# A change to a kernel

A Trainium2 kernel in raw Bass. Each change is traced through the code before it is run; then its result is given, and at the end why.

## The inputs

From the reference program:

~~~python
kernel_name = 'mk_decoder_preln_d2_seqx_r4_66af73'
~~~

The reference program's inputs, by name, type and shape:

~~~text
x: float32 [4, 512, 256]
ctx_1024: float32 [4, 512, 256]
L0_attn_W_attn: float32 [768, 256]
L0_attn_b_attn: float32 [768]
L0_attn_W_proj: float32 [256, 256]
L0_attn_b_proj: float32 [256]
L0_ffn_router_w: float32 [8, 256]
L0_ffn_experts_bias: float32 [8]
L0_ffn_w1: float32 [8, 256, 512]
L0_ffn_w3: float32 [8, 256, 512]
L0_ffn_w2: float32 [8, 512, 256]
L0_ffn_sw1: float32 [1, 256, 512]
L0_ffn_sw3: float32 [1, 256, 512]
L0_ffn_sw2: float32 [1, 512, 256]
L1_attn_W_qkv: float32 [768, 256]
L1_attn_b_qkv: float32 [768]
L1_attn_W_out: float32 [256, 256]
L1_attn_b_out: float32 [256]
L1_xattn_Wq: float32 [256, 256]
L1_xattn_bq: float32 [256]
L1_xattn_Wkv: float32 [256, 512]
L1_xattn_bkv: float32 [512]
L1_xattn_Wo: float32 [256, 256]
L1_xattn_bo: float32 [256]
L1_ffn_gate_w: float32 [8, 256]
L1_ffn_w1: float32 [8, 1024, 256]
L1_ffn_w2: float32 [8, 256, 1024]
L1_ffn_w3: float32 [8, 1024, 256]
~~~

## The kernel

This version passes the check below. Parts that the changes do not touch are left out, as marked.

~~~python
from contextlib import ExitStack
from itertools import accumulate
import numpy as np
import concourse.bass as bass
from concourse import mybir
F32 = mybir.dt.float32
F32R = mybir.dt.float32r
BF16 = mybir.dt.bfloat16
I32 = mybir.dt.int32
U32 = mybir.dt.uint32
ALU = mybir.AluOpType
ACT = mybir.ActivationFunctionType
AX = mybir.AxisListType
P = 128
B, T, D = 4, 512, 256
NT = T // P
CC = D // P
H, HD = 16, 16
GH = 4
NG = H // GH
# ... lines 21 to 24 left out
class Steps:
    def __init__(self, sem, per):
        self.sem, self.per = sem, per
    def begin(self, eng):
        eng.sem_inc(self.sem, self.per)
    def count(self, b, step):
        return (b + 1) * self.per + step + 1
    def wait(self, eng, b, step):
        eng.wait_ge(self.sem, self.count(b, step))
# ... lines 34 to 45 left out
        self.sem, self.base = sem, [0, *accumulate(pers)]
    def wait(self, eng, b, step):
        value = self.base[b] + step + 1 if b >= 0 else 0
        if value > 0:
            eng.wait_ge(self.sem, value)
# ... lines 51 to 55 left out
def attention_slot(kinds, b, g):
    cross = kinds[b] == "cross"
    nxt = b + 1 if b + 1 < len(kinds) else None
    last = (b, g - 1) if g else (b - 1, NG - 1)
# ... lines 60 to 156 left out
def attention(nc, tag, x, const, stages):
# ... lines 158 to 166 left out
    with ExitStack() as ctx:
        def sb(name, shape, dt=F32):
            return ctx.enter_context(nc.sbuf_tensor(f"{tag}_sb_{name}", shape, dt))
        def ps(name, shape, dt=F32):
            return ctx.enter_context(nc.psum_tensor(f"{tag}_{name}", shape, dt))
        def sem(name):
            sems.append(nc.alloc_semaphore(name=f"{tag}_{name}"))
            return sems[-1]
# ... lines 175 to 194 left out
        hi = sb("hi", [P, 4, T], F32R)
        lo = sb("lo", [P, 4, T], F32R)
# ... lines 197 to 214 left out
        if causal:
            halves, before, span = sb("halves", [P, 3, 2, P]), sb("before", [P, P]), sb("span", [P, BLK])
# ... lines 217 to 309 left out
        def _(sp):
            def weights(n):
# ... lines 312 to 432 left out
        def _(dve):
# ... lines 434 to 491 left out
            def row_max(b, g, j):
# ... lines 493 to 496 left out
                last = (qt + 1) * P if causal else T
# ... lines 498 to 538 left out
        def _(act):
            def prep(b, use, _):
                if use < 2:
                    m_ready.wait(act, b, use)
                    act.activation(xnT[:, use, :], product(b, use), ACT.Copy).then_inc(m_act.sem, 1)
# ... lines 544 to 552 left out
                elif causal:
# ... lines 554 to 557 left out
                    act.activation(hi[:, i, :], qk[:, i, :], ACT.Copy).then_inc(hi_done.sem, 1)
            def negate_rows(b, g, _):
                row_ready.wait(act, b, g)
                act.activation(mT[:, g, :], m_ps[0:GH, :], ACT.Copy, scale=-1.0).then_inc(row_read.sem, 1)
# ... lines 562 to 589 left out
            def copy_o(b, g, _):
                if kinds[b] != "cross":
                    pv_done.wait(act, b, NT * g + NT - 1)
                    o_turned.wait(act, b, g - 1)
                    act.activation(o[:, :], o_ps[:, :], ACT.Copy).then_inc(o_copied.sem, 1)
                elif g % 2:
                    pv_done.wait(act, b, NT * g + NT - 1)
                    out_ready.wait(act, b, g - 2)
                    act.activation(ox[:, :], o_ps[:, :], ACT.Copy).then_inc(ox_copied.sem, 1)
            def copy_back(b, g, _):
# ... lines 600 to 602 left out
                act.activation(oT[:, :], m_ps[:, :], ACT.Copy).then_inc(oT_copied.sem, 1)
            run({"PREP": prep, "S": exps, "O": copy_o, "M": negate_rows, "N": copy_back, "STACK": first_stack})
        @block.tensor
        def _(pe):
            m_reader = [None]
            def take_m(steps, b, step):
                if m_reader[0]:
                    last, lb, lstep = m_reader[0]
                    last.wait(pe, lb, lstep)
                m_reader[0] = (steps, b, step)
            def prep(b, use, _):
# ... lines 614 to 626 left out
                elif use < 6:
# ... lines 628 to 633 left out
                    if cross and i == 1:
                        pe.wait_ge(ctx_in, (b % B + 1) * 16)
# ... lines 636 to 639 left out
                else:
                    src = ctxT if cross else xnT
                    for t in (2 * (use - 6), 2 * (use - 6) + 1):
                        cols = at[:, (t % 2) * D:(t % 2 + 1) * D]
# ... lines 644 to 649 left out
            def scores_by_query(b, g, j):
# ... lines 651 to 655 left out
                last = (qt + 1) * P if causal else T
# ... lines 657 to 700 left out
            def probs_v(b, g, kt):
# ... lines 702 to 707 left out
                first, last = kt == 0, kt == NT - 1
                if cross:
                    first, last = first and g % 2 == 0, last and g % 2 == 1
# ... lines 711 to 745 left out
def load_constants(nc, ctx, x, inputs):
    const = {}
    def sb(name, shape, dt=F32):
        const[name] = ctx.enter_context(nc.sbuf_tensor(f"const_{name}", shape, dt))
# ... lines 750 to 756 stand in the diff
    for name in ("ident_b", "mask_q", "mask_k"):
        sb(name, [P, 2, P], BF16)
# ... lines 759 to 761 left out
        const[name] = ctx.enter_context(nc.semaphore(name))
    const["x_back"] = [ctx.enter_context(nc.semaphore(f"x_back{b}")) for b in range(B)]
    const["out_stored"] = ctx.enter_context(nc.semaphore("out_stored"))
    made = ctx.enter_context(nc.semaphore("const_made"))
    with nc.Block() as block:
        @block.sync
        def _(sp):
            sp.dma_start(x[:, 0:NT, :], inputs["x"][0].rearrange("(t p) d -> p t d", p=P)).then_inc(const["x0_in"], 16)
            sp.dma_start(ident[:, :], inputs["ident"]).then_inc(const["ident_in"], 16)
# ... lines 771 to 778 left out
def geglu(nc, tag, x, const, w):
    with ExitStack() as ctx:
        def sb(name, shape, dt=F32):
            return ctx.enter_context(nc.sbuf_tensor(f"{tag}_sb_{name}", shape, dt))
# ... lines 783 to 786 left out
        FC = T // P
# ... lines 788 to 798 left out
        g_ps = ps("g_ps", [P, FC, T])
        y_ps = ps("y_ps", [P, 2, 2, D])
# ... lines 801 to 807 left out
        g_ready = steps("g_ready", FC)
        g_gelu = steps("g_gelu", FC)
        h_done = steps("h_done", FC)
# ... lines 811 to 830 left out
        def _(sp):
            def context_in(b):
                wait_all(sp, (g_ready, b - 1, FC - 1))
# ... lines 834 to 844 left out
        def _(dve):
            for s in (ln_stats, xn_done, t_read, h_done, x_added):
                s.begin(dve)
            def gate(b):
                for f in range(FC):
                    g_gelu.wait(dve, b, f)
                    y_ready.wait(dve, b - 1, 1)
                    dve.tensor_tensor(h[:, f, :], g_ps[:, f, :], gelu[:, f, :], ALU.mult).then_inc(h_done.sem, 1)
            def add(b, j):
                y_ready.wait(dve, b, j)
                xs = x[:, bass.ds(b * NT + 2 * j, 2), :]
                dve.tensor_tensor(xs, y_ps[:, j, :, :], xs, ALU.add).then_inc(x_added.sem, 1)
            def transposed(b):
                for c in range(CC):
                    t_ready.wait(dve, b, c)
                    g_ready.wait(dve, b - 1, FC - 1)
# ... lines 861 to 865 left out
        def _(act):
            g_gelu.begin(act)
            def gate(b):
                for f in range(FC):
                    g_ready.wait(act, b, f)
                    h_done.wait(act, b - 1, f)
                    act.activation(gelu[:, f, :], g_ps[:, f, :], ACT.Gelu_apprx_tanh).then_inc(g_gelu.sem, 1)
            run(act, {"G": gate})
        @block.tensor
        def _(pe):
            for s in (t_ready, g_ready, y_ready):
                s.begin(pe)
            def transpose(b):
                xn_done.wait(pe, b, NT - 1)
                for c in range(CC):
                    t_read.wait(pe, b - 1, c)
                    for t in range(NT):
                        ins = pe.transpose(t_ps[:, c, t * P:(t + 1) * P], xn[:, t, c * P:(c + 1) * P],
                                           const["ident"][:, :])
                    ins.then_inc(t_ready.sem, 1)
            def hidden(b):
                pe.wait_ge(ctxT_in, (b + 1) * 16)
                t_read.wait(pe, b, CC - 1)
                for f in range(FC):
                    h_done.wait(pe, b - 1, f)
# ... lines 891 to 893 left out
                    ins.then_inc(g_ready.sem, 1)
            def output(b, j):
                if j == 0:
                    pe.wait_ge(ctxN_in, (b + 1) * 16)
                    h_done.wait(pe, b, FC - 1)
# ... lines 899 to 906 left out
def inverse_deviation(pool, b, mv, rstd, const, ln_stats, ln_rstd, xn_done):
    ln_stats.wait(pool, b, 2 * NT - 1)
    xn_done.wait(pool, b - 1, NT - 1)
    pool.tensor_tensor(rstd[:, 0, :], mv[:, :, 1], const["eps"][:, :], ALU.add).then_inc(ln_rstd.sem, 1)
    ln_rstd.wait(pool, b, 0)
    pool.tensor_tensor(rstd[:, 1, :], rstd[:, 0, :], const["minus_half"][:, :], ALU.pow).then_inc(ln_rstd.sem, 1)
def normalise(dve, b, x, stats, mv, rstd, xn, nothing, ln_stats, ln_rstd, xn_done, xn_read, last_read):
    ln_stats.wait(dve, b - 1, 2 * NT - 1)
    for t in range(NT):
        dve.bn_stats(stats[:, t, :], x[:, bass.ds(b * NT + t, 1), :]).then_inc(ln_stats.sem, 1)
# ... lines 917 to 926 left out
    for t in range(NT):
        dve.tensor_scalar(xn[:, t, :], x[:, bass.ds(b * NT + t, 1), :], mv[:, t, 0:1],
                          rstd[:, 1, t:t + 1], ALU.subtract, ALU.mult).then_inc(xn_done.sem, 1)
E, TOP = 8, 2
BLK = 256
HALVES = BLK // P
NTILE = B * NT
# ... lines 934 to 940 stand in the diff
    def wait(self, eng, n, step=0):
        value = n * self.per + step + 1
        if value > 0:
            eng.wait_ge(self.sem, value)
ALL, TOKENS, WEIGHTS = slice(0, 5), slice(0, 2), slice(2, 5)
PARTS = (ALL, TOKENS, WEIGHTS)
# ... lines 947 to 952 stand in the diff
    yield "LN2", 0, 0
    yield "TURN", 0, 0
# ... lines 955 to 1009 left out
    def chunk(n, f):
        yield "G", n, f
        h_first = nf > 2 and f == nf - 1
        if h_first:
            yield "H", n, f
        if n + 1 < nblocks:
            yield "W", n + 1, f
        if nf == 2:
            yield "V", n, f
# ... lines 1019 to 1040 stand in the diff
    FC = width // P
    NF = FC // 2
    n2 = 2 if NF == 2 else 1
    NS = B * T // BLK if shared else 0
    nsets = NBLK + (1 if shared else 0)
    schedule = list(moe_schedule(shared, NF))
    total = const["sum1" if out is not None else "sum0"]
# ... lines 1048 to 1051 left out
    def set_of(n):
        return n - NS + 1 if shared and n >= NS else 0 if shared else n
    def last_block(s):
# ... lines 1055 to 1060 stand in the diff
        def ps(name, shape):
            return ctx.enter_context(nc.psum_tensor(f"{tag}_{name}", shape, F32))
        def sem(name):
            return ctx.enter_context(nc.semaphore(f"{tag}_{name}"))
# ... lines 1065 to 1067 left out
        h_hi = sb("h_hi", [P, 2, FC, BLK], F32R)
        h_lo = sb("h_lo", [P, 2, FC, BLK], F32R)
        rows_hi = sb("rows_hi", [P, 2, CC, BLK], F32R)
        rows_lo = sb("rows_lo", [P, 2, CC, BLK], F32R)
        late = sb("late", [P, 4, 2 * HALVES * D])
        silu, h = late[:, 0, :].rearrange("p (f n) -> p f n", f=2), late[:, 1, :].rearrange("p (f n) -> p f n", f=2)
# ... lines 1074 to 1090 left out
        r = {n: sb(n, [P, NTILE, E]) for n in ("lg", "eq", "cand", "oh0", "oh1", "l2", "ab", "df", "keep",
                                               "row", "mine")}
        both = sb("both", [P, NTILE, E], BF16)
# ... lines 1094 to 1105 stand in the diff
        share, less = sb("share", [P, TOP, NTILE, 3], BF16), sb("less", [P, TOP, NTILE])
        row_f = sb("row_f", [P, 2, HALVES, NBLK])
        row_holds = sb("row_holds", [P, HALVES, 5, NBLK])
        row_token, row_weight = sb("row_token", [P, HALVES, NBLK]), sb("row_weight", [P, HALVES, NBLK])
        add_to, take = sb("add_to", [P, HALVES, NBLK], U32), sb("take", [P, HALVES, NBLK], U32)
        g_ps = ps("g_ps", [P, 2, 2, 2 * BLK])
        y_ps = ps("y_ps", [P, 2, HALVES, D])
        t_ps = ps("t_ps", [P, 2, CC * BLK])
        l_ps = y_ps[:, 1, :, :].rearrange("p t d -> p (t d)")[:, 0:NTILE * E].rearrange("p (t e) -> p t e", e=E)
        rank_ps = t_ps[:, 0, 0:NTILE * E].rearrange("p (t e) -> p t e", e=E)
# ... lines 1116 to 1121 left out
        turned = t_ps[:, :, :].rearrange("p k (c n) -> p k c n", c=CC)
        router_in = sem("router_in")
        ln_stats, ln_rstd = Tally(sem("ln_stats"), 2 * NT), Tally(sem("ln_rstd"), 2)
        xn_done, xn_turned = Tally(sem("xn_done"), NT), Tally(sem("xn_turned"), CC)
        xnT_done, logits_ready = Tally(sem("xnT_done"), CC), Tally(sem("logits_ready"))
# ... lines 1127 to 1129 left out
        spot_made, tokens_read, listed = Tally(sem("spot_made")), sem("tokens_read"), sem("listed")
# ... lines 1131 to 1133 left out
        w13_in = [sem(f"w13_in{f}") for f in range(NF)]
        w2_in = [sem(f"w2_in{k}") for k in range(n2)]
        rows_in = [sem(f"rows_in{k}") for k in range(2)]
        stored = [sem(f"stored{k}") for k in range(2)]
        rows_turned, rows_split, rows_done = (Tally(sem(n)) for n in ("rows_turned", "rows_split", "rows_done"))
        w13_split, w13_done, w2_split, w2_done = (Tally(sem(n), NF)
# ... lines 1140 to 1153 stand in the diff
                cols = slice(2 * f * P, (2 * f + 2) * P)
                for n, name in enumerate(("w1", "w3")):
                    sp.dma_start(raw13[:, n, :, cols],
                                 w[name][bass.ds(e, 1), :, cols].rearrange("o (c p) f -> p (o c) f", p=P)
                                 ).then_inc(w13_in[f], 16)
            def load_w2(s, e):
                sp.dma_start(raw2[:, s % n2, :, :], w["w2"][bass.ds(e, 1)].rearrange("o (c p) d -> p (o c) d", p=P)
# ... lines 1161 to 1167 stand in the diff
                             ).then_inc(xn_stored, 16)
            def first_loads(*_):
                sp.wait_ge(experts_known, 1)
                s = 1 if shared else 0
                e = expert(s)
                if not shared:
                    sp.wait_ge(xn_stored, B * 16)
                    xn_turned.wait(sp, B - 1, CC - 1)
# ... lines 1176 to 1178 left out
                if shared:
                    load_w2(s, e)
                    w2_done.wait(sp, 0, NF - 1)
# ... lines 1182 to 1187 left out
            def next_w2(n, f):
                s = set_of(n) + n2
                if new_set(n) and f == NF - 1 and s < nsets:
                    w2_done.wait(sp, s - n2, NF - 1)
# ... lines 1192 to 1200 left out
            def second_w2(*_):
                if not shared:
                    w2_done.wait(sp, 0, NF - 1)
# ... lines 1204 to 1210 left out
            sp.dma_start(rbias[:, :], w["router_bias"].to_broadcast([P, E])).then_inc(router_in, 16)
            if shared:
                for f in range(NF):
                    load_w13(E, f)
                load_w2(0, E)
            else:
                sp.dma_start(total[0:B * T].rearrange("(n p) d -> p n d", p=P), x[:, :, :]).then_inc(summed, 16)
# ... lines 1218 to 1224 stand in the diff
                                 total[b * T:(b + 1) * T].rearrange("(t p) d -> p t d", p=P)
                                 ).then_inc(const["x_back"][b], 16)
            else:
                sp.dma_start(out.rearrange("b t d -> (b t) d"), total[0:B * T]).then_inc(const["out_stored"], 16)
                sp.wait_ge(const["out_stored"], 16)
        @block.gpsimd
        def _(pool):
            def ln(b, _):
                ln_stats.wait(pool, b, 2 * NT - 1)
                xn_done.wait(pool, b - 2, NT - 1)
                pool.tensor_tensor(rstd[:, b % 2, 0, :], mv[:, b % 2, :, 1], const["eps"][:, :], ALU.add
                                   ).then_inc(ln_rstd.sem, 1)
                ln_rstd.wait(pool, b, 0)
# ... lines 1238 to 1246 stand in the diff
                pool.wait_ge(listed, 1)
                gather(0)
                gather(1)
            def next_rows(n, _):
                e = n - NS
                if 0 <= e < NBLK - 2:
                    rows_turned.wait(pool, e)
# ... lines 1254 to 1268 stand in the diff
                for k in range(TOP):
                    for n in range(3):
                        pool.tensor_tensor(held[:, k, :, 2 + n, :], own[:, k, :, :],
# ... lines 1272 to 1275 left out
        def _(act):
            def turned_rows(b, _):
                for c in range(CC):
                    xn_turned.wait(act, b, c)
                    act.activation(xnT[:, c, b * T:(b + 1) * T], t_ps[:, c, :], ACT.Copy).then_inc(xnT_done.sem, 1)
# ... lines 1281 to 1284 left out
            def rows_of(n, _):
                if n < NS:
                    xnT_done.wait(act, n // 2, CC - 1)
                else:
# ... lines 1289 to 1295 stand in the diff
                    g_ready.wait(act, last_block(s - 2), f)
                for n, hi in enumerate((hi1, hi3)):
                    ins = act.activation(two_chunks(hi, s % 2, f), two_chunks(raw13, n, f), ACT.Copy)
                ins.then_inc(w13_split.sem, 1)
            def split_w2(s, f):
# ... lines 1301 to 1303 left out
                act.activation(hi2[:, s % n2, 2 * f:2 * f + 2, :], raw2[:, s % n2, 2 * f:2 * f + 2, :],
                               ACT.Copy).then_inc(w2_split.sem, 1)
# ... lines 1306 to 1310 left out
                    split_w13(set_of(n), f)
            def next_w2(n, f):
                if new_set(n):
# ... lines 1314 to 1326 stand in the diff
        def _(dve):
            def ln(b, _):
                if b >= 2:
# ... lines 1330 to 1338 left out
            def normal(b, _):
                ln_stats.wait(dve, b, 2 * NT - 1)
                ln_rstd.wait(dve, b, 1)
                for t in range(NT):
                    dve.tensor_scalar(xn[:, b, t, :], x[:, b * NT + t, :], mv[:, b % 2, t, 0:1],
                                      rstd[:, b % 2, 1, t:t + 1], ALU.subtract, ALU.mult).then_inc(xn_done.sem, 1)
            step = [0]
            def then(ins):
                step[0] += 1
                ins.then_inc(routed, 1)
# ... lines 1349 to 1358 stand in the diff
                                 tokens_read=tokens_read, listed=listed, weights_held=weights_held,
# ... lines 1360 to 1367 stand in the diff
                    ins = dve.tensor_tensor(two_chunks(lo, s % 2, f), two_chunks(raw13, n, f),
                                            two_chunks(hi, s % 2, f).bitcast(F32), ALU.subtract)
# ... lines 1370 to 1381 left out
            def next_w2(n, f):
                if new_set(n):
# ... lines 1384 to 1412 stand in the diff
        @block.tensor
        def _(pe):
# ... lines 1415 to 1431 left out
            def rank(*_):
                pe.wait_ge(chosen, 1)
                xnT_done.wait(pe, B - 1, CC - 1)
# ... lines 1435 to 1442 left out
            def lists(c, part):
                spot_made.wait(pe, c)
                if part != 1 and c == 0:
                    pe.wait_ge(weights_held, 3 * TOP)
                if part == 2 and c == 0:
                    pe.wait_ge(logits_read, 1)
                at, cols = weights_ps if part == 2 else held_ps, PARTS[part]
# ... lines 1450 to 1458 left out
                        ins.then_inc(weights_listed, 1)
            def turn_rows(n, _):
# ... lines 1461 to 1467 stand in the diff
                    else:
# ... lines 1469 to 1475 stand in the diff
            def three_passes(at, chunks):
                passes = [(s[a], m[b]) for s, m in chunks for a, b in ((0, 0), (1, 0), (0, 1))]
                for n, (s, m) in enumerate(passes):
# ... lines 1479 to 1497 stand in the diff
                    if new_set(n) or n == 0:
                        w2_done.wait(pe, s, NF - 1)
# ... lines 1500 to 1503 left out
                    h_done.wait(pe, n, NF - 1)
                    y_read.wait(pe, n - 2)
                tokens = slice(t * P, (t + 1) * P)
# ... lines 1507 to 1518 stand in the diff
    def one(t):
        return at[t][:, :]
# ... lines 1521 to 1526 stand in the diff
        then(dve.tensor_tensor(full("eq"), full(src), wide(m), ALU.not_equal))
        then(dve.scalar_tensor_tensor(full("cand"), full("eq"), float(E), by_expert, ALU.mult, ALU.add))
        then(dve.tensor_reduce(one("first"), full("cand"), AX.X, ALU.min))
        then(dve.tensor_tensor(full(oh), wide("first"), by_expert, ALU.is_equal))
    def top1(*_):
        sems["logits_ready"].wait(dve, B - 1)
# ... lines 1533 to 1541 left out
    def unmasked(k, _):
# ... lines 1543 to 1551 left out
        if drop is not None:
            then(dve.scalar_tensor_tensor(full(keep), full(drop), 0.0, full(keep), ALU.is_equal, ALU.mult))
        then(dve.tensor_tensor(full(ex), full("lg"), wide(m), ALU.subtract))
# ... lines 1555 to 1576 stand in the diff
        dve.wait_ge(sems["exp_done"], 2 if phi else 1)
        if phi:
# ... lines 1579 to 1585 left out
            then(dve.tensor_tensor(at["weight"][:, 1, :], one("ex"), at["weight"][:, 0, :], ALU.mult))
        whole = full("weight")
        for n in range(3):
            part = at["share"][:, :, :, n]
            then(dve.tensor_copy(part, whole))
            if n < 2:
                then(dve.tensor_tensor(full("less"), whole, part, ALU.subtract))
# ... lines 1593 to 1611 stand in the diff
        for k in range(TOP):
            own, held = at["own"][:, k, :, :], at["held"][:, k, :, :, :]
            then(dve.scalar_tensor_tensor(held[:, :, 0, :], iota[:, 0:NTILE].unsqueeze(2).to_broadcast([P, NTILE, NBLK]),
                                          float(P), own, ALU.mult, ALU.mult))
            then(dve.tensor_scalar(held[:, :, 1, :], own, const["token"][:, 0:1], None, ALU.mult))
# ... lines 1617 to 1622 left out
    def lists(*_):
        none, some = at["row_f"][:, 0, :, :], at["row_f"][:, 1, :, :]
# ... lines 1625 to 1627 left out
        then(dve.tensor_tensor(full("row_token"), at["row_holds"][:, :, 0, :], at["row_holds"][:, :, 1, :], ALU.add))
        then(dve.tensor_scalar(some, full("row_token"), -1.0, 0.0, ALU.add, ALU.max))
        then(dve.tensor_copy(full("take"), some))
        dve.sem_inc(sems["listed"], 1)
        then(dve.scalar_tensor_tensor(none, full("row_token"), 0.0, const["token"][:, NTILE:].unsqueeze(2).to_broadcast(
            [P, HALVES, NBLK]), ALU.is_equal, ALU.mult))
        then(dve.tensor_tensor(none, none, full("row_token"), ALU.add))
        then(dve.tensor_scalar(none, none, -1.0, None, ALU.add))
        then(dve.tensor_copy(full("add_to"), none))
# ... lines 1637 to 1641 left out
        then(dve.tensor_tensor(full("row_weight"), at["row_holds"][:, :, 2, :], at["row_holds"][:, :, 3, :], ALU.add))
        then(dve.tensor_tensor(full("row_weight"), full("row_weight"), at["row_holds"][:, :, 4, :], ALU.add))
# ... lines 1644 to 1649 left out
        const = load_constants(nc, ctx, x, inputs)
# ... lines 1651 to 1664 left out
def layout(i):
    a = {"x": i["x"], "ctx": i["ctx_1024"], "ctxT": i["ctx_1024"].transpose(0, 2, 1)}
    at = np.arange(P)
    a["ident"] = np.eye(P, dtype=np.float32)
    a["rope"] = np.tile(rope_factor().T, (P // HD, 1))
# ... lines 1670 to 1676 stand in the diff
    def by_two_groups(wt, cross):
        rows = wt.reshape(NG // 2, 2, GH, HD, D)
# ... lines 1679 to 1711 left out
~~~

## The check

Each version is built for the chip and then run in the instruction-level simulator with its race detector on. The run must end, and the outputs must be finite and agree with the reference within bounds. A version can fail by a data race, a semaphore race, a deadlock, NaN or inf, wrong values, a read of memory that it has not written, or a refusal by the build. The simulator fills memory that was never written with NaN and refuses most reads of bytes that still belong to an earlier tile.

## Change 1, to the kernel above

~~~diff
--- before.py
+++ after.py
@@ -750,7 +750,7 @@
         return const[name]
     ident, rope, ones = sb("ident", [P, P]), sb("rope", [P, T]), sb("ones", [P, P])
     minus_half, eps = sb("minus_half", [P, NT]), sb("eps", [P, NT])
-    iota, token = sb("iota", [P, 32]), sb("token", [P, NTILE + HALVES])
+    iota, token = sb("iota", [P, 32 + 3 * NBLK + 1]), sb("token", [P, NTILE + HALVES])
     const["xn"] = nc.dram_tensor("xn_dram", (B * T, D), F32, kind="Internal").ap()
     for n in range(2):
         const[f"sum{n}"] = nc.dram_tensor(f"sum{n}_dram", (B * T + BLK, D), F32, kind="Internal").ap()
@@ -934,7 +934,14 @@
 NPLACE = TOP * NTILE
 SPOTS = 8
 NSPOT = NPLACE // SPOTS
-NBLK = (B * T * TOP - E) // BLK + E
+NLARGE, NSMALL = B * T * TOP // BLK, E - 1
+NBLK = NLARGE + NSMALL
+NROWS = NLARGE * BLK + NSMALL * P
+ORDER = [0, 1] + [u for k in range(NSMALL) for u in (2 * k + 2, 2 * k + 3, NLARGE + k)]
+def halves(e):
+    return HALVES if ORDER[e] < NLARGE else 1
+def halves_to(e):
+    return sum(halves(n) for n in range(e % 2, e + 1, 2))
 class Tally:
     def __init__(self, sem, per=1):
         self.sem, self.per = sem, per
@@ -947,6 +954,8 @@
 def moe_schedule(shared, nf):
     nshared = B * T // BLK if shared else 0
     nblocks = nshared + NBLK
+    def small(n):
+        return n >= nshared and halves(n - nshared) == 1
     yield "IDLE", 20 if shared else 12, 0
     yield "LN1", 0, 0
     yield "LN1", 1, 0
@@ -1019,22 +1028,63 @@
         if not h_first:
             yield "H", n, f
         yield from between.get(n * nf + f, ())
+    def prepared(n, *chunks):
+        if n < nblocks:
+            for f in chunks:
+                yield "W", n, f
     yield from chunk(0, 0)
     yield "T", 1, 0
     yield from chunk(0, 1)
     for n in range(nblocks):
         ahead = nblocks - 1 - n
-        for f in range(2, nf):
-            yield from chunk(n, f)
-        for t in range(HALVES):
+        if small(n):
             if ahead:
-                yield from chunk(n + 1, t)
-            if t == 0 and ahead >= 2:
+                yield from chunk(n + 1, 0)
+            if ahead >= 2:
                 yield "T", n + 2, 0
-            yield "Y", n, t
+            if ahead and nf > 2:
+                yield from prepared(n + 1, 3)
+                yield from chunk(n + 1, 1)
+            yield "Y", n, 0
+            if ahead and nf == 2:
+                yield from chunk(n + 1, 1)
+        else:
+            for f in range(2, nf):
+                yield from chunk(n, f)
+            if ahead and small(n + 1) and nf == 2:
+                yield from prepared(n + 2, 0)
+                yield "G", n + 1, 1
+                yield "V", n + 1, 0
+                yield "V", n + 1, 1
+                if ahead >= 2:
+                    yield "T", n + 2, 0
+                for t in range(HALVES):
+                    yield "Y", n, t
+                yield "H", n + 1, 1
+                yield from prepared(n + 2, 1)
+            elif ahead and small(n + 1):
+                yield "G", n + 1, 1
+                yield from prepared(n + 2, 0)
+                if ahead >= 2:
+                    yield "T", n + 2, 0
+                yield "Y", n, 0
+                yield "H", n + 1, 1
+                yield "G", n + 1, 3
+                yield from prepared(n + 2, 1)
+                yield "Y", n, 1
+                yield "H", n + 1, 3
+            else:
+                for t in range(HALVES):
+                    if ahead:
+                        yield from chunk(n + 1, t)
+                    if t == 0 and ahead >= 2:
+                        yield "T", n + 2, 0
+                    yield "Y", n, t
         if ahead and nf > 2:
             for f in range(nf):
                 yield "V", n + 1, f
+            if small(n + 1):
+                yield from prepared(n + 2, 2)
 def over_experts(t):
     return t[:, :].unsqueeze(2).to_broadcast([P, NTILE, E])
 def moe(nc, tag, x, const, w, width, phi, shared, out=None):
@@ -1055,6 +1105,14 @@
         return s + NS - 1 if shared else s
     def new_set(n):
         return n > 0 and (not shared or n >= NS)
+    def small(n):
+        return n >= NS and halves(n - NS) == 1
+    chunks = [(n, f) for n in range(NS + NBLK) for f in range(1 if small(n) else 0, NF, 2 if small(n) else 1)]
+    slot = {at: i % 2 for i, at in enumerate(chunks)}
+    last = {at: chunks[i - 2] for i, at in enumerate(chunks) if i >= 2}
+    def wait_last(tally, eng, n, f):
+        if (n, f) in last:
+            tally.wait(eng, *last[n, f])
     with ExitStack() as ctx:
         def sb(name, shape, dt=F32):
             return ctx.enter_context(nc.sbuf_tensor(f"{tag}_sb_{name}", shape, dt))
@@ -1094,12 +1152,14 @@
         c1 = {n: sb(n, [P, NTILE]) for n in ("m1", "m2", "first", "ex", "den")}
         weight = sb("weight", [P, TOP, NTILE])
         at = sb("at", [P, TOP, NTILE])
-        c8 = {n: sb(n, [P, E]) for n in ("count", "used", "start", "end")}
-        c88 = {n: sb(n, [P, E, E]) for n in ("fills", "before")}
-        ends = sb("ends", [P, NBLK, E])
-        expert_f = sb("expert_f", [P, NBLK])
+        c8 = {n: sb(n, [P, E]) for n in ("count", "jump")}
+        c28 = {n: sb(n, [P, 2, E]) for n in ("used", "start", "end")}
+        fills, before = sb("fills", [P, E, E]), sb("before", [P, 2, E, E])
+        passed, expert_f = sb("passed", [P, 2, NBLK]), sb("expert_f", [P, NBLK])
         block_expert = sb("block_expert", [P, NBLK], I32)
         upto = sb("upto", [P, NPLACE, NBLK + 1], BF16)
+        ends = upto[:, :, :].rearrange("p k n -> p (k n)").bitcast(F32)[:, 0:2 * NBLK * E].rearrange(
+            "p (k n e) -> p k n e", k=2, e=E)
         own = sb("own", [P, TOP, NTILE, NBLK], BF16)
         nblock, row_at = sb("nblock", [P, NPLACE]), sb("row_at", [P, NPLACE])
         held = sb("held", [P, TOP, NTILE, 5, NBLK], BF16)
@@ -1140,14 +1200,27 @@
                                                   for n in ("w13_split", "w13_done", "w2_split", "w2_done"))
         g_ready, g_silu, h_made, h_split, h_done = (Tally(sem(n), NF)
                                                     for n in ("g_ready", "g_silu", "h_made", "h_split", "h_done"))
+        h_turned = Tally(sem("h_turned"), NF)
         y_ready, y_read = Tally(sem("y_ready")), Tally(sem("y_read"))
         block = ctx.enter_context(nc.Block())
         def two_chunks(t, k, f):
             return t[:, k, :, 2 * f * P:(2 * f + 2) * P]
+        def width_of(n):
+            return P if small(n) else BLK
         def rows_of_block(n):
             if n < NS:
                 return xnT[:, :, n * BLK:(n + 1) * BLK]
-            return turned[:, n % 2, :, :]
+            return turned[:, n % 2, :, 0:width_of(n)]
+        def steps_of(n):
+            return 2 if small(n) else 1
+        def hidden_of(t, n, f):
+            if small(n):
+                return t[:, n % 2, 2 * f - 2:2 * f + 2, 0:P]
+            return t[:, n % 2, 2 * f:2 * f + 2, :]
+        def gated(n, f):
+            at = slot[n, f]
+            whole = g_ps[:, at, 0, :] if small(n) else h[:, at, :]
+            return whole.rearrange("p (c n) -> p c n", n=width_of(n))
         @block.sync
         def _(sp):
             def load_w13(e, f):
@@ -1161,7 +1234,7 @@
                              ).then_inc(w2_in[s % n2], 16)
             def expert(s):
                 n = last_block(s) - NS
-                return sp.value_load(block_expert[0:1, n:n + 1], min_val=0, max_val=E - 1)
+                return sp.value_load(block_expert[0:1, ORDER[n]:ORDER[n] + 1], min_val=0, max_val=E - 1)
             def store_rows(b, _):
                 xn_done.wait(sp, b, NT - 1)
                 sp.dma_start(const["xn"][b * T:(b + 1) * T].rearrange("(t p) d -> p t d", p=P), xn[:, b, :, :]
@@ -1218,7 +1291,7 @@
             run({"TURN": store_rows, "LOAD": first_loads, "W": next_w13, "V": next_w2, "C": second_w13,
                  "CV": second_w2, "WEIGHED": first_w2, "Y": begin_sum})
             for k in range(2):
-                sp.wait_ge(stored[k], (NBLK + 1 - k) // 2 * 32)
+                sp.wait_ge(stored[k], halves_to(NBLK - 1 - (NBLK - 1 - k) % 2) * 16)
             if out is None:
                 for b in range(B):
                     sp.dma_start(x[:, b * NT:(b + 1) * NT, :],
@@ -1238,9 +1311,10 @@
                 pool.tensor_tensor(rstd[:, b % 2, 1, :], rstd[:, b % 2, 0, :], const["minus_half"][:, :], ALU.pow
                                    ).then_inc(ln_rstd.sem, 1)
             def gather(e):
-                for t in range(HALVES):
+                for t in range(halves(e)):
+                    at = take[:, t, ORDER[e]:ORDER[e] + 1]
                     pool.indirect_dma_start(rows[:, e % 2, t, :], None, const["xn"],
-                                            bass.IndirectOffsetOnAxis(ap=take[:, t, e:e + 1], axis=0)
+                                            bass.IndirectOffsetOnAxis(ap=at, axis=0)
                                             ).then_inc(rows_in[e % 2], 16)
             def first_rows(*_):
                 pool.wait_ge(xn_stored, B * 16)
@@ -1254,15 +1328,16 @@
                     gather(e + 2)
             def add_up(n, t):
                 e = n - NS
-                if e < 0 or t < HALVES - 1:
+                if e < 0 or t < halves(e) - 1:
                     return
                 y_read.wait(pool, n)
                 if e:
-                    pool.wait_ge(stored[(e - 1) % 2], ((e - 1) // 2 + 1) * 32)
+                    pool.wait_ge(stored[(e - 1) % 2], halves_to(e - 1) * 16)
                 else:
                     pool.wait_ge(summed, (NS if shared else 1) * 16)
-                for t in range(HALVES):
-                    pool.indirect_dma_start(total, bass.IndirectOffsetOnAxis(ap=add_to[:, t, e:e + 1], axis=0),
+                for t in range(halves(e)):
+                    at = add_to[:, t, ORDER[e]:ORDER[e] + 1]
+                    pool.indirect_dma_start(total, bass.IndirectOffsetOnAxis(ap=at, axis=0),
                                             y[:, e % 2, t, :], None, compute_op=ALU.add).then_inc(stored[e % 2], 16)
             def held_weights(*_):
                 pool.wait_ge(weights_known, 2)
@@ -1289,7 +1364,8 @@
                     rows_turned.wait(act, n - NS)
                 g_ready.wait(act, n - 2, NF - 1)
                 rows_done.wait(act, n - 2)
-                act.activation(rows_hi[:, n % 2, :, :], rows_of_block(n), ACT.Copy).then_inc(rows_split.sem, 1)
+                act.activation(rows_hi[:, n % 2, :, 0:width_of(n)], rows_of_block(n), ACT.Copy
+                               ).then_inc(rows_split.sem, 1)
             def split_w13(s, f):
                 act.wait_ge(w13_in[f], (s + 1) * 32)
                 if s >= 2:
@@ -1314,13 +1390,13 @@
                     split_w2(set_of(n), f)
             def gate(n, f):
                 g_ready.wait(act, n, f)
-                h_made.wait(act, n, f - 2)
-                act.activation(silu[:, f % 2, :], g_ps[:, f % 2, 0, :], ACT.Silu).then_inc(g_silu.sem, 1)
+                wait_last(h_made, act, n, f)
+                at = slot[n, f]
+                act.activation(silu[:, at, :], g_ps[:, at, 0, :], ACT.Silu).then_inc(g_silu.sem, steps_of(n))
             def split_h(n, f):
-                h_made.wait(act, n, f)
+                (h_turned if small(n) else h_made).wait(act, n, f)
                 y_ready.wait(act, n - 2)
-                act.activation(h_hi[:, n % 2, 2 * f:2 * f + 2, :].rearrange("p c n -> p (c n)"), h[:, f % 2, :],
-                               ACT.Copy).then_inc(h_split.sem, 1)
+                act.activation(hidden_of(h_hi, n, f), gated(n, f), ACT.Copy).then_inc(h_split.sem, steps_of(n))
             run({"TURN": turned_rows, "EXP": exp, "T": rows_of, "C": split_w13, "CV": first_w2, "W": next_w13,
                  "V": next_w2, "G": gate, "H": split_h})
         @block.vector
@@ -1349,10 +1425,11 @@
                 dve.wait_ge(routed, step[0])
             routing = route(dve, then, const, phi, weights_ps,
                             dict(l_ps=l_ps, rank_ps=rank_ps, count_ps=count_ps, held_ps=held_ps, rbias=rbias, both=both,
-                                 weight=weight, at=at, ends=ends, expert_f=expert_f, block_expert=block_expert,
+                                 weight=weight, at=at, ends=ends, fills=fills, before=before, passed=passed,
+                                 expert_f=expert_f, block_expert=block_expert,
                                  upto=upto, own=own, nblock=nblock, row_at=row_at, held=held, spots=spots, row_f=row_f,
                                  row_holds=row_holds, add_to=add_to, take=take, share=share, less=less,
-                                 row_token=row_token, row_weight=row_weight) | r | c1 | c8 | c88,
+                                 row_token=row_token, row_weight=row_weight) | r | c1 | c8 | c28,
                             dict(router_in=router_in, logits_ready=logits_ready, logits_read=logits_read,
                                  to_exp=to_exp, exp_done=exp_done, chosen=chosen, ranked=ranked,
                                  experts_known=experts_known, spot_made=spot_made, tokens_listed=tokens_listed,
@@ -1360,8 +1437,9 @@
                                  weights_listed=weights_listed, weighed=weighed, weights_known=weights_known))
             def rows_of(n, _):
                 rows_split.wait(dve, n)
-                dve.tensor_tensor(rows_lo[:, n % 2, :, :], rows_of_block(n), rows_hi[:, n % 2, :, :].bitcast(F32),
-                                  ALU.subtract).then_inc(rows_done.sem, 1)
+                at = (slice(None), n % 2, slice(None), slice(0, width_of(n)))
+                dve.tensor_tensor(rows_lo[at], rows_of_block(n), rows_hi[at].bitcast(F32), ALU.subtract
+                                  ).then_inc(rows_done.sem, 1)
             def rest_w13(s, f):
                 w13_split.wait(dve, s, f)
                 for n, (hi, lo) in enumerate(((hi1, lo1), (hi3, lo3))):
@@ -1384,29 +1462,29 @@
                     rest_w2(set_of(n), f)
             def hidden(n, f):
                 g_silu.wait(dve, n, f)
-                h_done.wait(dve, n, f - 2)
-                dve.tensor_tensor(h[:, f % 2, :], g_ps[:, f % 2, 1, :], silu[:, f % 2, :], ALU.mult
-                                  ).then_inc(h_made.sem, 1)
+                wait_last(h_done, dve, n, f)
+                at = slot[n, f]
+                dve.tensor_tensor(h[:, at, :], g_ps[:, at, 1, :], silu[:, at, :], ALU.mult
+                                  ).then_inc(h_made.sem, steps_of(n))
             def rest_h(n, f):
                 h_split.wait(dve, n, f)
                 y_ready.wait(dve, n - 2)
-                at = (slice(None), n % 2, slice(2 * f, 2 * f + 2), slice(None))
-                dve.tensor_tensor(h_lo[at].rearrange("p c n -> p (c n)"), h[:, f % 2, :],
-                                  h_hi[at].bitcast(F32).rearrange("p c n -> p (c n)"), ALU.subtract
-                                  ).then_inc(h_done.sem, 1)
+                dve.tensor_tensor(hidden_of(h_lo, n, f), gated(n, f), hidden_of(h_hi, n, f).bitcast(F32), ALU.subtract
+                                  ).then_inc(h_done.sem, steps_of(n))
             def output(n, t):
-                if t < HALVES - 1:
+                e = n - NS
+                if t < (halves(e) if e >= 0 else HALVES) - 1:
                     return
                 y_ready.wait(dve, n)
-                e = n - NS
                 if e < 0:
                     xs = x[:, 2 * n:2 * n + 2, :]
                     ins = dve.tensor_tensor(xs, y_ps[:, n % 2, :, :], xs, ALU.add)
                 else:
                     if e >= 2:
-                        dve.wait_ge(stored[e % 2], e // 2 * 32)
-                    ins = dve.tensor_tensor(y[:, e % 2, :, :], y_ps[:, n % 2, :, :],
-                                            row_weight[:, :, e:e + 1].to_broadcast([P, HALVES, D]), ALU.mult)
+                        dve.wait_ge(stored[e % 2], halves_to(e - 2) * 16)
+                    some = slice(0, halves(e))
+                    weights = row_weight[:, some, ORDER[e]:ORDER[e] + 1].to_broadcast([P, halves(e), D])
+                    ins = dve.tensor_tensor(y[:, e % 2, some, :], y_ps[:, n % 2, some, :], weights, ALU.mult)
                 ins.then_inc(y_read.sem, 1)
             run({"LN1": ln, "LN2": normal, "T": rows_of, "C": rest_w13, "CV": first_w2,
                  "W": next_w13, "V": next_w2, "G": hidden, "H": rest_h, "Y": output} | routing)
@@ -1461,7 +1539,7 @@
                 e = n - NS
                 if e < 0:
                     return
-                pe.wait_ge(rows_in[e % 2], (e // 2 + 1) * 32)
+                pe.wait_ge(rows_in[e % 2], halves_to(e) * 16)
                 if e == 0:
                     if shared:
                         pe.wait_ge(weighed, 1)
@@ -1469,7 +1547,7 @@
                         pe.wait_ge(tokens_read, 1)
                 rows_done.wait(pe, n - 2)
                 for c in range(CC):
-                    for t in range(HALVES):
+                    for t in range(halves(e)):
                         ins = pe.transpose(turned[:, n % 2, c, t * P:(t + 1) * P],
                                            rows[:, e % 2, t, c * P:(c + 1) * P], const["ident"][:, :])
                 ins.then_inc(rows_turned.sem, 1)
@@ -1479,19 +1557,35 @@
                     ins = pe.matmul(at, s, m, start=n == 0, stop=n == len(passes) - 1)
                 return ins
             def hidden(n, f):
-                s = set_of(n)
-                if f == 0:
+                s, at = set_of(n), slot[n, f]
+                if f < steps_of(n):
                     rows_done.wait(pe, n)
                 if new_set(n) or n == 0:
                     w13_done.wait(pe, s, f)
-                h_made.wait(pe, n, f - 2)
+                if (n, f) in last:
+                    (h_done if small(last[n, f][0]) else h_made).wait(pe, *last[n, f])
                 for half, (hi, lo) in enumerate(((hi1, lo1), (hi3, lo3))):
+                    if small(n):
+                        cols = slice((2 * f - 2) * P, (2 * f + 2) * P)
+                        ins = three_passes(g_ps[:, at, half, :],
+                                           [((rows_hi[:, n % 2, c, 0:P], rows_lo[:, n % 2, c, 0:P]),
+                                             (hi[:, s % 2, c, cols], lo[:, s % 2, c, cols])) for c in range(CC)])
+                        continue
                     for j in range(2):
                         cols = slice((2 * f + j) * P, (2 * f + j + 1) * P)
-                        ins = three_passes(g_ps[:, f % 2, half, j * BLK:(j + 1) * BLK],
+                        ins = three_passes(g_ps[:, at, half, j * BLK:(j + 1) * BLK],
                                            [((hi[:, s % 2, c, cols], lo[:, s % 2, c, cols]),
                                              (rows_hi[:, n % 2, c, :], rows_lo[:, n % 2, c, :])) for c in range(CC)])
-                ins.then_inc(g_ready.sem, 1)
+                ins.then_inc(g_ready.sem, steps_of(n))
+            def turn_hidden(n, f):
+                if not small(n):
+                    return
+                at = slot[n, f]
+                h_made.wait(pe, n, f)
+                for j in range(2 * BLK // P):
+                    cols = slice(j * P, (j + 1) * P)
+                    ins = pe.transpose(g_ps[:, at, 0, cols], h[:, at, cols], const["ident"][:, :])
+                ins.then_inc(h_turned.sem, steps_of(n))
             def output(n, t):
                 s = set_of(n)
                 if t == 0:
@@ -1507,12 +1601,12 @@
                 ins = three_passes(y_ps[:, n % 2, t, :],
                                    [((h_hi[:, n % 2, f, tokens], h_lo[:, n % 2, f, tokens]),
                                      (hi2[:, s % n2, f, :], lo2[:, s % n2, f, :])) for f in range(FC)])
-                if t == HALVES - 1:
+                if t == (1 if small(n) else HALVES) - 1:
                     ins.then_inc(y_ready.sem, 1)
             def idle(n, _):
                 keep_warm(pe, g_ps[:, 0, 0, :], const, n)
             run({"IDLE": idle, "TURN": turn, "LOGITS": logits, "RANK": rank, "LIST": lists, "T": turn_rows, "G": hidden,
-                 "Y": output})
+                 "H": turn_hidden, "Y": output})
 def route(dve, then, const, phi, weights_ps, at, sems):
     def full(t):
         return at[t][:, :, :]
@@ -1521,6 +1615,8 @@
     def wide(t):
         return over_experts(at[t])
     iota = const["iota"]
+    first_place = iota[:, 32:32 + NBLK + 1]
+    counted_from = iota[:, 32 + NBLK + 1:32 + 3 * NBLK + 1].rearrange("p (k n) -> p k n", k=2)
     by_expert = iota[:, 0:E].unsqueeze(1).to_broadcast([P, NTILE, E])
     def top(src, m, oh):
         then(dve.tensor_reduce(one(m), full(src), AX.X, ALU.max))
@@ -1555,22 +1651,28 @@
         then(dve.tensor_scalar(full(ex), full(ex), 0.0, None, ALU.min))
         dve.sem_inc(sems["to_exp"], 1)
     def experts(*_):
-        fills, before = full("fills"), full("before")
+        fills, before = full("fills"), at["before"]
+        used, start, end = full("used"), full("start"), full("end")
+        half = iota[:, 32 + NBLK + 1:32 + NBLK + 1 + E].unsqueeze(1).to_broadcast([P, E, E])
         along = iota[:, 0:E].unsqueeze(1).to_broadcast([P, E, E])
         down = iota[:, 0:E].unsqueeze(2).to_broadcast([P, E, E])
         dve.wait_ge(sems["ranked"], 1)
         then(dve.tensor_copy(one("count"), at["count_ps"]))
-        then(dve.scalar_tensor_tensor(fills, along, float(BLK), one("count").unsqueeze(2).to_broadcast([P, E, E]),
+        then(dve.scalar_tensor_tensor(fills, half, float(BLK), one("count").unsqueeze(2).to_broadcast([P, E, E]),
                                       ALU.mult, ALU.is_lt))
-        then(dve.tensor_reduce(one("used"), fills, AX.X, ALU.add))
-        then(dve.tensor_tensor(before, along, down, ALU.is_lt))
-        then(dve.tensor_tensor(before, before, one("used").unsqueeze(1).to_broadcast([P, E, E]), ALU.mult))
-        then(dve.tensor_reduce(one("start"), before, AX.X, ALU.add))
-        then(dve.tensor_tensor(one("end"), one("start"), one("used"), ALU.add))
-        then(dve.tensor_tensor(full("ends"), one("end").unsqueeze(1).to_broadcast([P, NBLK, E]),
-                               iota[:, 0:NBLK].unsqueeze(2).to_broadcast([P, NBLK, E]), ALU.is_le))
-        then(dve.tensor_reduce(one("expert_f"), full("ends"), AX.X, ALU.add))
-        then(dve.tensor_scalar(one("expert_f"), one("expert_f"), float(E - 1), None, ALU.min))
+        then(dve.tensor_reduce(used[:, 0, :], fills, AX.X, ALU.add))
+        then(dve.scalar_tensor_tensor(used[:, 1, :], used[:, 0, :], float(BLK), one("count"), ALU.mult, ALU.is_lt))
+        then(dve.tensor_tensor(fills, along, down, ALU.is_lt))
+        for k in range(2):
+            then(dve.tensor_tensor(before[:, k, :, :], fills, used[:, k, :].unsqueeze(1).to_broadcast([P, E, E]), ALU.mult))
+        then(dve.tensor_reduce(start, before[:, :, :, :], AX.X, ALU.add))
+        then(dve.tensor_tensor(end, start, used, ALU.add))
+        for k in range(2):
+            then(dve.tensor_tensor(at["ends"][:, k, :, :], end[:, k, :].unsqueeze(1).to_broadcast([P, NBLK, E]),
+                                   counted_from[:, k, :].unsqueeze(2).to_broadcast([P, NBLK, E]), ALU.is_le))
+        then(dve.tensor_reduce(full("passed"), at["ends"], AX.X, ALU.add))
+        then(dve.scalar_tensor_tensor(one("expert_f"), at["passed"][:, 0, :], float(E - 1), at["passed"][:, 1, :],
+                                      ALU.min, ALU.min))
         then(dve.tensor_copy(one("block_expert"), one("expert_f")))
         dve.sem_inc(sems["experts_known"], 1)
     def shares(*_):
@@ -1593,19 +1695,27 @@
                 whole = full("less")
         dve.sem_inc(sems["weights_known"], 1)
     def rows(*_):
-        then(dve.scalar_tensor_tensor(full("row"), one("start").unsqueeze(1).to_broadcast([P, NTILE, E]),
-                                      float(BLK), at["rank_ps"], ALU.mult, ALU.add))
+        def each(t):
+            return t.unsqueeze(1).to_broadcast([P, NTILE, E])
+        used, start, end = full("used"), full("start"), full("end")
+        then(dve.scalar_tensor_tensor(one("jump"), end[:, 0, :], 2.0, start[:, 1, :], ALU.mult, ALU.add))
+        then(dve.tensor_scalar(one("jump"), one("jump"), -float(P), float(NROWS - P), ALU.mult, ALU.add))
+        then(dve.scalar_tensor_tensor(full("cand"), each(used[:, 0, :]), float(BLK), at["rank_ps"], ALU.mult, ALU.is_le))
+        then(dve.tensor_tensor(full("cand"), full("cand"), each(one("jump")), ALU.mult))
+        then(dve.scalar_tensor_tensor(full("row"), each(start[:, 0, :]), float(BLK), at["rank_ps"], ALU.mult, ALU.add))
+        then(dve.tensor_tensor(full("row"), full("row"), full("cand"), ALU.add))
         for k in range(TOP):
             then(dve.tensor_tensor(full("cand"), full("row"), full(f"oh{k}"), ALU.mult))
             then(dve.tensor_reduce(at["at"][:, k, :], full("cand"), AX.X, ALU.add))
     def places(*_):
         to = at["at"][:, :, :].rearrange("p k t -> p (k t)")
         upto, own = full("upto"), at["own"][:, :, :, :].rearrange("p k t n -> p (k t) n")
-        then(dve.scalar_tensor_tensor(upto, iota[:, 0:NBLK + 1].unsqueeze(1).to_broadcast([P, NPLACE, NBLK + 1]),
-                                      float(BLK), to.unsqueeze(2).to_broadcast([P, NPLACE, NBLK + 1]),
-                                      ALU.mult, ALU.is_le))
+        then(dve.tensor_tensor(upto, first_place.unsqueeze(1).to_broadcast([P, NPLACE, NBLK + 1]),
+                               to.unsqueeze(2).to_broadcast([P, NPLACE, NBLK + 1]), ALU.is_le))
         then(dve.tensor_reduce(one("nblock"), upto, AX.X, ALU.add))
         then(dve.scalar_tensor_tensor(one("row_at"), one("nblock"), -float(BLK), to, ALU.mult, ALU.add))
+        then(dve.tensor_scalar(one("nblock"), one("nblock"), -float(NLARGE + 1), 0.0, ALU.add, ALU.max))
+        then(dve.scalar_tensor_tensor(one("row_at"), one("nblock"), float(P), one("row_at"), ALU.mult, ALU.add))
         then(dve.tensor_tensor(own, upto[:, :, 0:NBLK], upto[:, :, 1:NBLK + 1], ALU.subtract))
         dve.sem_inc(sems["weights_known"], 1)
     def held_tokens(*_):
@@ -1670,7 +1780,10 @@
     whole = np.stack([a["ident"], np.where(at[None] > at[:, None], NEG, 0),
                       np.where(at[None] < at[:, None], NEG, 0)]).astype(np.float32)
     a["halves"] = np.tile(whole.reshape(3, 2, P // 2, P).transpose(2, 0, 1, 3), (2, 1, 1, 1))
-    a["iota"] = np.tile(np.arange(32, dtype=np.float32), (P, 1))
+    large, small = np.arange(NLARGE), np.arange(NSMALL)
+    a["iota"] = np.tile(np.concatenate([
+        np.arange(32), large * BLK, NLARGE * BLK + P * np.arange(NSMALL + 1), large + 0.5, NLARGE + 0.5 * small,
+        2 * (NLARGE - 1 - large) + NSMALL, NSMALL - 1 - small]).astype(np.float32), (P, 1))
     a["token"] = (at[:, None] + P * np.arange(NTILE + HALVES)[None] + 1).astype(np.float32)
     a["span"] = np.tile(np.arange(-BLK, 0, dtype=np.float32), (P, 1))
     a["before"] = (at[:, None] < at[None]).astype(np.float32)
~~~

### Trace

1. Hunks in order.
- `iota` grows to 32+3*NBLK+1 columns.
- `NBLK` becomes NLARGE+NSMALL. `ORDER`, `halves` and `halves_to` are new.
- `moe_schedule` gets `small`, `prepared` and a new order for G, W, V, T, Y, H.
- `moe` gets `slot`, `last` and `wait_last`.
- Routing buffers `used`, `start`, `end`, `before` gain a dimension of 2, and `passed` is new. `ends` aliases `upto`.
- New tally `h_turned`. New helpers `width_of`, `steps_of`, `hidden_of`, `gated`.
- `block_expert`, `take`, `add_to` and `row_weight` are indexed through `ORDER`. `rows_in` and `stored` waits use `halves_to`.
- ACT, DVE and PE use `slot` for the PSUM and SBUF pair. Small blocks put tokens on partitions, then PE transposes h into `g_ps[:, at, 0, :]`.
- `route` computes large and small block places. `layout` fills the wider `iota`.

2. Constants. B*T=2048, so NLARGE=4096//256=16, NSMALL=7, NBLK=23. The old value was 4088//256+8=23, so it is unchanged. ORDER is 0,1,2,3,16,4,5,17,...,14,15,22, which is 23 entries. Small positions are e=4,7,...,22. `iota` has 32+16+8+16+7+16+7=102 columns, and the tile has 32+69+1=102. They agree.

3. Routing. `half` is iota[56:64]=0.5..7.5, so `used[:,0]` counts a remainder above 128 as a large block, and `used[:,1]` marks a remainder of 1 to 128. For a small place, row = end0*256+r-256*end0-128*start1+4864 = r+4864-128*start1, so small blocks fill from the end. Can large blocks pass 16? Yes, but block 16 then takes rows 4096..4351, the small blocks 0 and 1, and `counted_from` 16+0.5*k names them. Total halves are at most 4088//128+8=39=32+7. An eighth small block lands at row 3968, in large block 15, where counted_from[1]=7 gives expert 7. For small k, nblock=17+k and `row_at` becomes to-256*(17+k)+128*k, which is the place minus 256. The arithmetic holds.

4. `ends`: 2*23*8=368 fp32 in `upto`, 32*24*2=1536 bytes=384 fp32. `ends` is last read by the reduce into `passed`, before `places` writes `upto`, with `then` waiting on `routed` between instructions. No overlap.

5. DMA counts. `halves_to(4)`=2+2+1=5, and `rows_in[0]` gets 16 for each of the gathers for e=0,2,4: 80. The final SP wait takes e=22 for k=0 and e=21 for k=1. Each matches its increments.

6. Does G order match `chunks`? With nf=4, a large n gives G(n,2), G(n,3), G(n+1,1), G(n+1,3), and small n+1 then gives G(n+2,0), G(n+2,1). It is ascending. With nf=2 it is G(n,1), G(n+1,1), G(n+2,0), also ascending. Slots alternate as listed.

7. W order with nf=4: after small block m-1's G work come W(m,0), W(m,1), W(m,2), then `chunk(m, 0)` yields W(m+1,0) before `prepared(n + 1, 3)` yields W(m,3). With s as m's set, `w13_split` counts 4s+3, 4s+4, 4s+5. Can DVE stick at W(m+1,0), which needs 4s+5? ACT reaches W(m,3) after H(m,0) and T(m+1), and neither needs a later DVE item. PE's G(m,3) can see w13_done at 4s+4 early, yet it also waits `h_made` for (m,1), which DVE issues after W(m,3) on its strict FIFO queue. The printed lines show no fault here. The SP body of next_w13 is left out.

8. PSUM for a small chunk. `g_ps[:, at, half, :]` is 512 fp32, one bank. PE transposes after `h_made.wait(pe, n, f)`, which follows ACT's silu read through `g_silu`. The next writer of that slot waits `h_done` because `small(last[n, f][0])`. Within a bank × quadrant the accesses are ordered.

9. Tally values for jumps of 2. `wait` asks `n * self.per + step + 1`. For g_ready, large blocks add NF single steps, and a small one adds 2 at each odd f. After (n,1) the count is n*NF+2, which is exactly `wait(n, 1)`. g_silu, h_made, h_split and h_done follow the same sums.

10. Is `h_turned` counted the same way? It is `Tally(sem("h_turned"), NF)`. Its only increment is in `turn_hidden`, `ins.then_inc(h_turned.sem, steps_of(n))`, and that body begins `if not small(n): return`. Large blocks add nothing, and the name is new, so left-out old lines cannot add to it. The wait is `(h_turned if small(n) else h_made).wait(act, n, f)`.

11. Numbers for the first small block. Not shared: NS=0, n=4, f=1, so the wait asks 4*NF+2, that is 10 for NF=2 or 18 for NF=4. Shared: NS=8, n=12, asking 26 or 50. When PE has run H(n,1), the semaphore holds 2. Could later transposes supply the rest? With NF=2, PE goes on to G(n+1,0), whose slot's `last` is the large chunk (n-1,1) and may run. G(n+1,1) has last=(n,1), a small chunk, and waits `h_done` for it. That comes from `rest_h`, which waits `h_split`, which ACT issues only after its `h_turned` wait. With NF=4, at most H(n,3) brings it to 4, and G(n+1,0) waits h_done of (n,1). Both chains close on ACT's wait, so the count stays far below its target.

12. Remaining places. `y_ready` for a small block is incremented at t=0 and waited on per block. `y` and `y_ps` are written and read only in `some`. `rows_hi` and `rows_lo` are read only in 0:P for small blocks. These leave no unwritten reads.

13. Weighing. The routing, buffers and other tallies hold on the printed lines. The `h_turned` wait counts all blocks while its increment counts only small ones. ACT is expected to stop at the first small block on every schedule, with DVE, PE and SP behind it. No earlier fault was found, so the forecast is a deadlock.

Verdict before the run: it deadlocks (chance of passing: 3 in 100).

### Result

The version deadlocked.

~~~text
DeadlockException: Deadlock detected!
simulate(): machine quiescent with 5 timeline(s) still parked — deadlock:
  Core 0: PE waits for DVE, DVE waits for ACT, ACT waits for PE.
  The program has branches, so an instruction said to be still to come may never run.
  Core 0: PE is stuck at I-9691 (EventSemaphore, just before kernel.py:1557): l0m_h_done (Sem166) is 24 and must be >= 26. DVE I-8012 (TensorTensor, kernel.py:1472) would add 2, but comes 1 instruction after I-8011, where DVE is stuck; 30 more instructions would add to it.
  Core 0: DVE is stuck at I-8011 (EventSemaphore, just before kernel.py:1472): l0m_h_split (Sem165) is 24 and must be >= 26. ACT I-7003 (Activation, kernel.py:1399) would add 2, but comes 1 instruction after I-7002, where ACT is stuck; 30 more instructions would add to it.
  Core 0: ACT is stuck at I-7002 (EventSemaphore, just before kernel.py:1399): l0m_h_turned (Sem167) is 2 and must be >= 26. PE I-9866 (Matmult, kernel.py:1587) would add 2, but comes 162 instructions after I-9691, where PE is stuck; 5 more instructions would add to it.
  Core 0: PL is stuck at I-6495 (EventSemaphore, just before kernel.py:1340): l0m_y_read (Sem169) is 12 and must be >= 13. DVE I-8031 (TensorTensor, kernel.py:1487) would add 1, but comes 13 instructions after I-8011, where DVE is stuck; 18 more instructions would add to it.
  ... the rest is left out
~~~

## Trying a fix

Steps 10, 11 and 13 found this fault. At ACT's `h_turned` wait the semaphore is 2 and must reach 26, which is 12*2+2; h_split and h_done stop at 24. The repair is to supply a wait that counts only small chunks, matching `turn_hidden`.

~~~diff
--- before.py
+++ after.py
@@ -1111,4 +1111,5 @@
     slot = {at: i % 2 for i, at in enumerate(chunks)}
     last = {at: chunks[i - 2] for i, at in enumerate(chunks) if i >= 2}
+    nth_small = {at: i for i, at in enumerate(at for at in chunks if small(at[0]))}
     def wait_last(tally, eng, n, f):
         if (n, f) in last:
@@ -1201,5 +1202,5 @@
         g_ready, g_silu, h_made, h_split, h_done = (Tally(sem(n), NF)
                                                     for n in ("g_ready", "g_silu", "h_made", "h_split", "h_done"))
-        h_turned = Tally(sem("h_turned"), NF)
+        h_turned = Tally(sem("h_turned"))
         y_ready, y_read = Tally(sem("y_ready")), Tally(sem("y_read"))
         block = ctx.enter_context(nc.Block())
@@ -1395,5 +1396,8 @@
                 act.activation(silu[:, at, :], g_ps[:, at, 0, :], ACT.Silu).then_inc(g_silu.sem, steps_of(n))
             def split_h(n, f):
-                (h_turned if small(n) else h_made).wait(act, n, f)
+                if small(n):
+                    h_turned.wait(act, nth_small[n, f])
+                else:
+                    h_made.wait(act, n, f)
                 y_ready.wait(act, n - 2)
                 act.activation(hidden_of(h_hi, n, f), gated(n, f), ACT.Copy).then_inc(h_split.sem, steps_of(n))
@@ -1586,5 +1590,5 @@
                     cols = slice(j * P, (j + 1) * P)
                     ins = pe.transpose(g_ps[:, at, 0, cols], h[:, at, cols], const["ident"][:, :])
-                ins.then_inc(h_turned.sem, steps_of(n))
+                ins.then_inc(h_turned.sem, 1)
             def output(n, t):
                 s = set_of(n)
~~~

The first small chunk now waits for 1, and each later one for one more, in the order in which PE turns them. ACT, DVE and PE can therefore pass the first small block. No buffer or semaphore is added. The remaining risk is what the deadlock hid: the W order with NF=4 against left-out SP lines, and values of small blocks never computed so far. The other printed counts agree, so a pass is likely. Chance of passing: 80 in 100.

The patched version passed the check.

The run bears out the cause: all seven small blocks pass once `h_turned` is counted per small chunk. It does not show the patch on a chip, where it was not run. The patch cures the fault, adds no order beyond ACT's needed wait for PE's transposes, and gives up no overlap or part of the change. No other printed tally counts small chunks alone, so none needs the same mending.

## Why change 1 failed

The deciding rule is that a wait's target must be reachable from the increments that can run before it. It follows from `Tally.wait` and the guard in `turn_hidden`. Before the change, `split_h` waited on `h_made`, which DVE raises for every chunk of every block, so a formula in `n` was right. A chip would hang too: the Trainium skill's page on debugging hangs lists unsatisfiable semaphore waits as a cause.

The trace in hindsight. Steps 10 and 11 decided it, with the skipped increment and the target for shared NF=2. Step 11 passes over Y(n,0), which for NF=2 comes before G(n+1,1) and already waits for `h_done` of (n,1), so PE stops earlier than that step says. For NF=4 PE stops already at H(n,3): its `h_made` wait needs DVE's G(n,3), which stands after DVE's H(n,1), so the count stays at 2 and does not reach the 4 that the step allows for. The cycle and the forecast are unchanged. The recount upholds 102 `iota` columns, NBLK 23, `ends` at 368 of 384 fp32, and 80 for `rows_in`. Step 7 rested partly on the left-out `next_w13` body, and it puts W(m,0) after all of block m-1's G work, while the schedule yields it before G(m-1,3); its argument does not depend on that. The patched version keeps the routing, `ORDER`, `halves_to` and the schedule unchanged, so the simulator raised nothing against them there; this settles nothing about a chip.

To carry over. When a new semaphore is given the same per-block count formula as existing ones but is incremented only for some blocks, compute the target of each wait, beginning with the first, and compare it with the total of the increments that can run before that wait is passed.
